# A change to a kernel

A Trainium2 kernel in raw Bass. Each change is traced through the code before it is run; then its result is given, and at the end why.

## The kernel

This version passes the check below. Parts that the changes do not touch are left out, as marked.

~~~python
from contextlib import ExitStack
import concourse.bass as bass
from concourse import mybir
P = 128
F32 = mybir.dt.float32
I32 = mybir.dt.int32
BF16 = mybir.dt.bfloat16
ALU = mybir.AluOpType
ACT = mybir.ActivationFunctionType
AX = mybir.AxisListType
ds = bass.ds
CHUNKS_PER_GROUP = 7
LAG = 5
EPS = 1e-5
def gnn_moe(nc, x, src_t, dst_t, dst_first, wgt_t, w_nbr, w_own, bias, Wr, br, ln_g, ln_b, W1, b1, W2, b2, out):
    D = x.shape[1]
    NT = x.shape[0] // P
    N = 3125
    NROW = NT * P
    NCH = src_t.shape[1]
    CG = CHUNKS_PER_GROUP
    NG = NCH // CG
    NIT = NG // 2
    E = b1.shape[0]
# ... lines 25 to 30 stand in the diff
    TRASH = NROW
    assert NCH == 2 * NIT * CG and NT == TG * NTG and KD == 2 and MT % 4 == 0
    assert LAG + 2 < NIT < NT + LAG
    ctx = ExitStack()
    with ctx:
        def sb(name, cols, dt=F32, parts=P):
            return ctx.enter_context(nc.sbuf_tensor(name, [parts, cols], dt))
        def bank(name, n=1):
            return ctx.enter_context(nc.psum_tensor(name, [P, n, 512], F32))
        def sem(name):
# ... lines 41 to 48 stand in the diff
        def early(cols):
            cut[0] += cols
            assert cut[0] <= E * KH * D
            return w2_sb[:, cut[0] - cols:cut[0]]
        agg_t = early(KD * AW)
# ... lines 54 to 77 stand in the diff
        eps_sb = sb("eps_sb", 1)
        bias_sb = sb("bias_sb", D)
        br_sb = sb("br_sb", E)
        wr_sb = sb("wr_sb", KD * E)
        lng_sb, lnb_sb = sb("lng_sb", KD * E), sb("lnb_sb", KD * E)
        stat = sb("stat", 2 * TG * 6)
        mv = sb("mv", NT * 2)
# ... lines 85 to 93 stand in the diff
        slot_i = sb("slot_i", 2 * NT, I32)
        part_i = sb("part_i", 4 * NT, I32)
# ... lines 96 to 121 stand in the diff
        least_ready = sem("least_ready")
        edge_tables, bad_summed, bad_ready = sem("edge_tables"), sem("bad_summed"), sem("bad_ready")
        gathered = [sem(f"gathered{k}") for k in range(2 * CG)]
        staged = [sem(f"staged{k}") for k in range(2)]
        s_ready, group_done, group_added = sem("s_ready"), sem("group_done"), sem("group_added")
        r_gathered = [sem(f"r_gathered{k}") for k in range(CG)]
        r_staged, r_s, r_done, r_added, r_shift = (
            sem("r_staged"), sem("r_s"), sem("r_done"), sem("r_added"), sem("r_shift"))
# ... lines 130 to 133 left out
        z_ready, stat2, var2, std2, rstd2, zn_scale, zn_ready, zn_out = (
            sem("z_ready"), sem("stat2"), sem("var2"), sem("std2"), sem("rstd2"), sem("zn_scale"), sem("zn_ready"),
            sem("zn_out"))
        z_tr, z_copied, logit_done, logit_added = (
            sem("z_tr"), sem("z_copied"), sem("logit_done"), sem("logit_added"))
        carried, pool_carried = sem("carried"), sem("pool_carried")
# ... lines 140 to 151 stand in the diff
        @block.sync
        def _(sp):
            for g in range(NTG):
# ... lines 155 to 158 left out
            sp.dma_start(wown_sb.rearrange("p (k n) -> p k n", k=KD),
                         w_own.rearrange("(k p) n -> p k n", p=P)).then_inc(small_in, 16)
            sp.dma_start(bias_sb[:, :], bias.rearrange("(a n) -> a n", a=1).to_broadcast([P, D])
                         ).then_inc(small_in, 16)
            sp.dma_start(br_sb[:, :], br.rearrange("(a n) -> a n", a=1).to_broadcast([P, E])
                         ).then_inc(small_in, 16)
# ... lines 165 to 193 stand in the diff
                        sp.wait_ge(group_done, 2 * i + half + 1)
                        stage(2 * i + 2 + half, half)
                if tile:
# ... lines 197 to 210 stand in the diff
            n = 0
            for t, v in ((ident, 0.0), (lower, 1.0), (ones, 1.0), (eps_sb, EPS)):
                pool.memset(t[:, :], v).then_inc(pool_step, 1)
# ... lines 214 to 226 left out
            pool.iota(node_id[:, :], [[P, NT]], base=1, channel_multiplier=1,
                      allow_small_or_imprecise_dtypes=True).then_inc(consts_ready, 1)
            pool.iota(trash_id[:, :], [[1, 1]], base=TRASH + 1, channel_multiplier=1,
                      allow_small_or_imprecise_dtypes=True).then_inc(consts_ready, 1)
            pool.iota(early_g[:, NG:2 * NG], [[P, NIT], [0, 2]], base=(1 - LAG) * P, channel_multiplier=0,
                      allow_small_or_imprecise_dtypes=True).then_inc(least_ready, 1)
            def gather(to, at, done):
                pool.indirect_dma_start(out=to, out_offset=None, in_=xn_dram,
                                        in_offset=bass.IndirectOffsetOnAxis(ap=at, axis=0)).then_inc(done, 16)
            pool.wait_ge(xn_out, 16 * NTG)
            pool.wait_ge(bad_ready, 1)
            bad = pool.value_load(bad_i[0:1, 0:1], min_val=0, max_val=1)
            with pool.If(bad):
                with pool.Fori(0, NT) as w:
                    with pool.Fori(0, NG) as g:
                        pool.wait_ge(r_done, w * NG + g + 1)
                        pool.dma_start(r_stage[:, :], src_t[:, ds(g * CG, CG)]).then_inc(r_staged, 16)
# ... lines 244 to 261 left out
            def rows(a, k):
                if not (isinstance(a, int) and a < 4):
                    pool.wait_ge(m_tr, a - 3)
                pool.tensor_copy(gat_stage[:, k:k + 1], slot_idx[:, ds(a, 1)]).then_inc(m_staged, 1)
                pool.wait_ge(m_staged, a + 1)
                pool.sem_inc(pool_carried, 1)
                pool.indirect_dma_start(
# ... lines 269 to 275 stand in the diff
                if not (isinstance(a, int) and a == 0):
                    pool.wait_ge(m_sum, 16 * a)
# ... lines 278 to 297 stand in the diff
            def step(ins):
# ... lines 299 to 316 stand in the diff
            step(dve.tensor_reduce(n_bad[:, 1:2], early_g[:, 0:NG], AX.X, ALU.add))
            step(dve.tensor_tensor(n_bad[:, 0:1], n_bad[:, 0:1], n_bad[:, 1:2], ALU.add))
            dve.tensor_scalar(n_bad[:, 2:3], n_bad[:, 0:1], -1.0, float(NCH + NG), ALU.mult, ALU.add
                              ).then_inc(edge_tables, 1)
            dve.wait_ge(bad_summed, 1)
# ... lines 322 to 353 stand in the diff
                    s = half * CG + k
                    last = dve.tensor_scalar(S[:, s * P:(s + 1) * P], iota_f[:, :], table[:, ds(c0 + k, 1)],
                                             wgt_sb[:, ds(c0 + k, 1)], ALU.is_equal, ALU.mult)
                last.then_inc(done, 1)
# ... lines 358 to 361 left out
            with dve.If(bad):
                dve.sem_inc(r_added, 1)
                dve.sem_inc(r_shift, 1)
                with dve.Fori(0, NT) as w:
                    with dve.Fori(0, NG) as g:
                        dve.wait_ge(r_done, w * NG + g + 1)
                        dve.wait_ge(r_shift, w + 1)
                        one_hots(rest, g * CG, 0, r_s)
# ... lines 370 to 384 stand in the diff
                dve.wait_ge(nbr_done, t + 1)
                dve.tensor_tensor(at, at, ps_o[:, 0, 0:D], ALU.add).then_inc(half_sum, 1)
                dve.wait_ge(half_sum, t + 1)
                dve.tensor_tensor(at, at, bias_sb[:, :], ALU.add).then_inc(x1_ready, 1)
# ... lines 389 to 394 left out
            def z_of(t):
                dve.wait_ge(std1, t + 1)
                dve.reciprocal(rs2[:, 0:1], rs2[:, 0:1]).then_inc(rstd1, 1)
                dve.wait_ge(rstd1, t + 1)
# ... lines 399 to 409 stand in the diff
            def zn_scale_of(t):
                dve.wait_ge(std2, t + 1)
                dve.reciprocal(rs2[:, 1:2], rs2[:, 1:2]).then_inc(rstd2, 1)
# ... lines 413 to 419 left out
            def iteration(i, chunks, norm, tile):
                if norm:
                    own_norm_of(i - LAG)
                if tile:
                    x1_of(i - LAG - 1)
                if chunks:
                    if not (isinstance(i, int) and i == 0):
                        dve.wait_ge(group_done, 2 * i - 1)
                    one_hots(rel, i * (2 * CG), 0, s_ready)
                if tile:
                    z_of(i - LAG - 1)
                if chunks:
                    if not (isinstance(i, int) and i == 0):
                        dve.wait_ge(group_done, 2 * i)
                    one_hots(rel, i * (2 * CG) + CG, 1, s_ready)
                if tile:
                    zn_scale_of(i - LAG - 1)
                if chunks:
                    for half in range(2):
                        g = 2 * i + half
                        base = dve.value_load(first_sb[0:1, ds(g, 1)], min_val=0, max_val=NROW)
                        dve.wait_ge(group_done, g + 1)
                        if not (isinstance(g, int) and g == 0):
                            dve.wait_ge(group_added, g)
                        sums(base, half, group_added)
                if tile:
                    logits_of(i - LAG - 1)
# ... lines 447 to 494 left out
            cnt, start, tiles, upto, tbase, off = per_e
# ... lines 496 to 510 left out
            for k, mask in enumerate((m1, m2)):
# ... lines 512 to 514 left out
                at = slot_i[:, k * NT:(k + 1) * NT]
                dve.tensor_scalar(part_i[:, 2 * k * NT:(2 * k + 1) * NT], at, 7, None, ALU.arith_shift_right)
                step(dve.tensor_scalar(part_i[:, (2 * k + 1) * NT:(2 * k + 2) * NT], at, P - 1, None, ALU.bitwise_and))
            step(dve.tensor_copy(place[:, :], part_i[:, :]))
            step(dve.tensor_scalar(tile_e[:, :], iota_f[:, 0:MT], tbase[:, 1:2], None, ALU.is_ge))
# ... lines 520 to 547 stand in the diff
                    if n == 0 and not (isinstance(a, int) and a == 0):
# ... lines 549 to 584 stand in the diff
                act.wait_ge(group_added, 2 * t + 2 * LAG)
                act.activation(tile_t[:, 0:KD * P].rearrange("p (k n) -> p k n", k=KD),
                               agg_v[:, :, ds(t * P, P)], ACT.Copy).then_inc(agg_copied, 1)
                act.wait_ge(own_tr, t + 1)
                act.activation(tile_t[:, KD * P:2 * KD * P], ps_t[:, 0, 0:KD * P], ACT.Copy).then_inc(own_copied, 1)
            def iteration(i, norm, tile):
                t = i - LAG - 1
                if tile:
                    act.wait_ge(var1, t + 1)
                    act.activation(rs2[:, 0:1], mv2[:, 1:2], ACT.Sqrt, bias=eps_sb[:, :]).then_inc(std1, 1)
                if norm:
                    copies(i - LAG)
                if tile:
                    act.wait_ge(var2, t + 1)
                    act.activation(rs2[:, 1:2], mv2[:, 3:4], ACT.Sqrt, bias=eps_sb[:, :]).then_inc(std2, 1)
# ... lines 600 to 611 stand in the diff
                iteration(i, True, True)
            def last_copies(t):
# ... lines 614 to 626 left out
            def scaled(a, k):
                e = act.value_load(tile_ei[0:1, ds(a, 1)], min_val=0, max_val=E - 1)
                act.wait_ge(m_tr, a + 1)
                if not (isinstance(a, int) and a < 2):
                    act.wait_ge(m_h, 2 * a - 2)
                for d in range(KD):
                    last = act.activation(xe_t[:, (k * KD + d) * P:(k * KD + d + 1) * P],
                                          ps_t[:, 0, d * P:(d + 1) * P], ACT.Identity,
                                          bias=lnb_sb[:, ds(e + d * E, 1)], scale=lng_sb[:, ds(e + d * E, 1)])
# ... lines 636 to 654 stand in the diff
            pe.wait_ge(consts_ready, 7)
            pe.matmul(ps_l[:, 0, 0:1], ones[:, :], n_bad[:, 2:3], start=True, stop=True).then_inc(bad_summed, 1)
            pe.wait_ge(small_in, 7 * 16)
            def products(half, rows_in, count, ready, count_s, free, count_f, done):
                for k in range(CG):
# ... lines 660 to 665 left out
                    for d in range(KD):
                        last = pe.matmul(ps_agg[:, 2 * half + d, 0:P], G[:, s * D + d * P:s * D + (d + 1) * P],
# ... lines 668 to 678 left out
            def group(i, half):
                first = isinstance(i, int) and i == 0
                products(half, gathered, 16 * i + 16, s_ready, 2 * i + half + 1,
                         group_added, None if first else 2 * i + half - 1, group_done)
            def own_transpose(t):
# ... lines 684 to 686 left out
                for d in range(KD):
                    last = pe.transpose(ps_t[:, 0, d * P:(d + 1) * P], one_tile[:, d * P:(d + 1) * P], ident[:, :])
                last.then_inc(own_tr, 1)
            def node_product(t):
# ... lines 691 to 694 left out
                for j, w in ((0, wnbr_sb), (1, wown_sb)):
                    for d in range(KD):
                        last = pe.matmul(ps_o[:, 0, 0:D], tile_t[:, (j * KD + d) * P:(j * KD + d + 1) * P],
                                         w[:, d * D:(d + 1) * D], start=(j + d == 0), stop=(j + d == KD))
                last.then_inc(nbr_done, 1)
            def z_transpose(t):
# ... lines 701 to 703 left out
                for d in range(KD):
                    last = pe.transpose(ps_l[:, 0, d * P:(d + 1) * P], zt[:, d * P:(d + 1) * P], ident[:, :])
                last.then_inc(z_tr, 1)
            def logits_of(t):
# ... lines 708 to 710 left out
                for d in range(KD):
                    last = pe.matmul(ps_l[:, 1, 0:E], z_t[:, d * P:(d + 1) * P], wr_sb[:, d * E:(d + 1) * E],
                                     start=(d == 0), stop=(d == KD - 1))
                last.then_inc(logit_done, 1)
            def iteration(i, chunks, norm, tile):
                if norm:
                    own_transpose(i - LAG)
                if chunks:
                    group(i, 0)
                if norm:
                    node_product(i - LAG)
                if tile:
                    z_transpose(i - LAG - 1)
                if chunks:
                    group(i, 1)
                if tile:
                    logits_of(i - LAG - 1)
# ... lines 728 to 734 left out
            with pe.Fori(NIT, NT + LAG) as i:
                iteration(i, False, True, True)
            iteration(NT + LAG, False, False, True)
# ... lines 738 to 761 stand in the diff
                    pe.wait_ge(m_xt, a)
                for d in range(KD):
                    last = pe.transpose(ps_t[:, 0, d * P:(d + 1) * P], xe[:, k * D + d * P:k * D + (d + 1) * P],
                                        ident[:, :])
                last.then_inc(m_tr, 1)
            def layer1(a, k, e):
# ... lines 768 to 789 stand in the diff
                    pe.wait_ge(m_gelu, 2 * a + n + 1)
                    if not (isinstance(a, int) and a == 0):
                        pe.wait_ge(m_htc, 2 * a - 1 + n)
                    for j in range(4):
                        last = pe.transpose(ps_ht[:, n, j * P:(j + 1) * P],
# ... lines 795 to 797 left out
            def tile(a, k, rows_ahead):
                if rows_ahead is not None:
                    rows_t(a + 1, (k + 1) % 4, rows_ahead)
                layer1(a, k % 2, expert(a))
                if not (isinstance(a, int) and a == 0):
                    layer2(a - 1, expert(a - 1))
# ... lines 804 to 815 stand in the diff
    import concourse.bacc as bacc
    from concourse.bass_utils import run_bass_kernel_spmd
    n, d = x.shape
    rows = -(-n // P) * P
    per_it = 2 * CHUNKS_PER_GROUP * P
    edges = -(-len(src) // per_it) * per_it
    experts, _, hidden = L0_ffn_W1.shape
# ... lines 823 to 825 left out
    arrays = {
# ... lines 827 to 832 left out
        "Wr": np.ascontiguousarray(np.asarray(L0_ffn_Wr).reshape(-1, P, experts).transpose(1, 0, 2).reshape(P, -1)),
        "br": np.asarray(L0_ffn_br),
# ... lines 835 to 844 stand in the diff
    args = [nc.dram_tensor(k, v.shape, mybir.dt.from_np(v.dtype), kind="ExternalInput").ap()
            for k, v in arrays.items()]
# ... lines 847 to 850 left out
~~~

## The check

Each version is built for the chip and then run in the instruction-level simulator with its race detector on. The run must end, and the outputs must be finite and agree with the reference within bounds. A version can fail by a data race, a semaphore race, a deadlock, NaN or inf, wrong values, a read of memory that it has not written, or a refusal by the build. The simulator fills memory that was never written with NaN and refuses most reads of bytes that still belong to an earlier tile.

## Change 1, to the kernel above

~~~diff
--- before.py
+++ after.py
@@ -25,6 +25,7 @@
     H = b1.shape[1]
     KD, KH = D // P, H // P
     MT = (2 * N + E * (P - 1)) // P
+    SURE = 2 * N // P // 4 * 4
     TG = 5
     NTG = NT // TG
     AW = NROW + P
@@ -41,8 +42,6 @@
             return ctx.enter_context(nc.semaphore(name))
         xn_dram = nc.dram_tensor("xn_dram", [NROW, D], F32).ap()
         ex_dram = nc.dram_tensor("ex_dram", [NROW + P, D], F32).ap()
-        b1s_dram = nc.dram_tensor("b1s_dram", [3, E * H], BF16).ap()
-        b2s_dram = nc.dram_tensor("b2s_dram", [3, E * D], BF16).ap()
         w1_sb = sb("w1_sb", E * KD * H)
         w2_sb = sb("w2_sb", E * KH * D)
         cut = [0]
@@ -54,24 +53,31 @@
         agg_v = agg_t.rearrange("p (k n) -> p k n", k=KD)
         xs = early(NT * D)
         wnbr_sb, wown_sb = early(KD * D), early(KD * D)
-        xg_stage = early(TG * D)
-        b1s_sb = sb("b1s_sb", E * H, BF16, 3)
-        b2s_sb = sb("b2s_sb", E * D, BF16, 3)
+        b2_sb = sb("b2_sb", E * D)
+        b1_sb = sb("b1_sb", E * H)
+        cut_b = [0]
+        def early_b(cols):
+            cut_b[0] += cols
+            assert cut_b[0] <= E * H
+            return b1_sb[:, cut_b[0] - cols:cut_b[0]]
+        S = early_b(2 * CG * P)
+        wgt_sb = early_b(NCH)
+        rel = early_b(NCH)
+        rest = early_b(NCH)
+        inside = early_b(NCH)
+        one_tile = early_b(D)
+        tile_t = early_b(2 * KD * P)
+        zt, zn, z_t = early_b(D), early_b(D), early_b(KD * P)
+        xg_stage = [early_b(TG * D), early(TG * D)]
         G = sb("G", 2 * CG * D)
-        S = sb("S", 2 * CG * P)
         dst_sb = sb("dst_sb", NCH, I32)
         first_sb = sb("first_sb", NG, I32)
-        wgt_sb = sb("wgt_sb", NCH)
-        rel = sb("rel", NCH)
-        rest = sb("rest", NCH)
-        inside = sb("inside", NCH)
         early_g = sb("early_g", 2 * NG)
         idx_stage, r_stage = sb("idx_stage", 2 * CG, I32), sb("r_stage", CG, I32)
         n_bad = sb("n_bad", 3)
         good = sb("good", 1)
         bad_i = sb("bad_i", 1, I32)
         ident, iota_f, ones, lower = sb("ident", P), sb("iota_f", P), sb("ones", P), sb("lower", P)
-        ones3 = sb("ones3", P, BF16, 3)
         iota_e, iota_e8 = sb("iota_e", NT * E), sb("iota_e8", NT * E)
         node_id = sb("node_id", NT)
         trash_id = sb("trash_id", 1)
@@ -85,9 +91,6 @@
         rstd = sb("rstd", NT)
         mv2, rs2 = sb("mv2", 4), sb("rs2", 2)
         nmr = sb("nmr", 1)
-        one_tile = sb("one_tile", D)
-        tile_t = sb("tile_t", 2 * KD * P)
-        zt, zn, z_t = sb("zt", D), sb("zn", D), sb("z_t", KD * P)
         logit = sb("logit", NT * E)
         small = [sb(f"small{i}", NT * E) for i in range(7)]
         per = [sb(f"per{i}", NT) for i in range(10)]
@@ -96,26 +99,23 @@
         place = sb("place", 4 * NT)
         per_e = [sb(f"per_e{i}", E) for i in range(6)]
         cnt_i = sb("cnt_i", 2 * E, I32)
-        hot_row, hot_tile = sb("hot_row", 2 * P), sb("hot_tile", 2 * 2 * MT)
+        hot_row, hot_tile = G[:, 0:2 * TG * P], G[:, 2 * TG * P:2 * TG * P + 4 * TG * MT]
         tok = sb("tok", 2 * MT)
         slot_idx = sb("slot_idx", MT, I32)
         tile_e, tile_ei = sb("tile_e", MT), sb("tile_ei", MT, I32)
+        tile_used, last_tile = sb("tile_used", MT, I32), sb("last_tile", 1, I32)
         gat_stage, sca_stage = sb("gat_stage", 4, I32), sb("sca_stage", 2, I32)
         hid, hid_t, xe, xe_t = G[:, 0:H], G[:, H:2 * H], G[:, 2 * H:2 * H + 4 * D], G[:, 2 * H + 4 * D:2 * H + 6 * D]
-        y = sb("y", 2 * D)
-        bpart = sb("bpart", 2 * (E * H // P))
-        bsplit = sb("bsplit", 3 * (E * H // P), BF16)
-        b2part = sb("b2part", 2 * (E * D // P))
-        b2split = sb("b2split", 3 * (E * D // P), BF16)
+        y = sb("y", 3 * D)
         ps_agg = bank("ps_agg", 4)
         ps_t = bank("ps_t")
         ps_o = bank("ps_o")
         ps_l = bank("ps_l", 2)
         ps_h, ps_ht = ps_agg[:, 0:2, :], ps_agg[:, 2:4, :]
         x_in = [sem(f"x_in{g}") for g in range(NTG)]
-        edges_in, small_in, w1_in, w2_in = sem("edges_in"), sem("small_in"), sem("w1_in"), sem("w2_in")
-        parts_in, parts_out, parts_back = sem("parts_in"), sem("parts_out"), sem("parts_back")
-        consts_ready, ones3_ready = sem("consts_ready"), sem("ones3_ready")
+        edges_in, small_in = sem("edges_in"), sem("small_in")
+        w1_in, w2_in, b1_in, b2_in = sem("w1_in"), sem("w2_in"), sem("b1_in"), sem("b2_in")
+        consts_ready = sem("consts_ready")
         dve_step, pool_step = sem("dve_step"), sem("pool_step")
         var_ready, std_ready = sem("var_ready"), sem("std_ready")
         xn_ready, xn_out = sem("xn_ready"), sem("xn_out")
@@ -140,12 +140,13 @@
         trash_zero, trash_out = sem("trash_zero"), sem("trash_out")
         shifted, exp_ready, masks_ready, ranks_ready = (
             sem("shifted"), sem("exp_ready"), sem("masks_ready"), sem("ranks_ready"))
-        hot_ready, hot_used, slots_ready = sem("hot_ready"), sem("hot_used"), sem("slots_ready")
+        hot_eq, hot_ids, hot_ready, hot_used, slots_ready = (
+            sem("hot_eq"), sem("hot_ids"), sem("hot_ready"), sem("hot_used"), sem("slots_ready"))
         m_staged, m_sstaged = sem("m_staged"), sem("m_sstaged")
         m_gath = [sem(f"m_gath{k}") for k in range(4)]
         m_tr, m_xt, m_h, m_gelu, m_ht, m_htc, m_y, m_yw = (
             sem("m_tr"), sem("m_xt"), sem("m_h"), sem("m_gelu"), sem("m_ht"), sem("m_htc"), sem("m_y"), sem("m_yw"))
-        m_sum = sem("m_sum")
+        m_sum, m_hb, m_yb = sem("m_sum"), sem("m_hb"), sem("m_yb")
         x_v = x.rearrange("(g t p) d -> g p t d", g=NTG, p=P)
         xn_v = xn_dram.rearrange("(g t p) d -> g p t d", g=NTG, p=P)
         block = ctx.enter_context(nc.Block())
@@ -165,29 +166,24 @@
             sp.dma_start(wr_sb[:, :], Wr).then_inc(small_in, 16)
             sp.dma_start(lng_sb[:, :], ln_g).then_inc(small_in, 16)
             sp.dma_start(lnb_sb[:, :], ln_b).then_inc(small_in, 16)
-            sp.dma_start(bpart[:, 0:E * H // P], b1.rearrange("e (q n) -> (e q) n", q=P // E)).then_inc(parts_in, 16)
-            sp.dma_start(b2part[:, 0:E * D // P], b2.rearrange("e (q n) -> (e q) n", q=P // E)).then_inc(parts_in, 16)
             for g in range(NTG):
                 sp.wait_ge(xn_ready, g + 1)
-                sp.dma_start(xn_v[g], xg_stage.rearrange("p (t d) -> p t d", t=TG)).then_inc(xn_out, 16)
+                sp.dma_start(xn_v[g], xg_stage[g % 2].rearrange("p (t d) -> p t d", t=TG)).then_inc(xn_out, 16)
             def stage(g, half):
                 sp.dma_start(idx_stage[:, half * CG:(half + 1) * CG], src_t[:, ds(g * CG, CG)]
                              ).then_inc(staged[half], 16)
             stage(0, 0)
             stage(1, 1)
-            for e in range(E):
-                sp.dma_start(w1_sb[:, e * KD * H:(e + 1) * KD * H], W1[:, e, :]).then_inc(w1_in, 16)
+            sp.dma_start(b2_sb[:, :], b2.rearrange("(a e) n -> a (e n)", a=1).to_broadcast([P, E * D])
+                         ).then_inc(b2_in, 16)
             sp.wait_ge(trash_zero, 1)
             sp.dma_start(ex_dram[TRASH:TRASH + P, :], y[:, 0:D]).then_inc(trash_out, 16)
             sp.dma_start(out[TRASH:TRASH + P, :], y[:, 0:D]).then_inc(trash_out, 16)
-            sp.wait_ge(parts_out, 6 * 16)
-            sp.dma_start(b1s_sb[:, :], b1s_dram).then_inc(parts_back, 16)
-            sp.dma_start(b2s_sb[:, :], b2s_dram).then_inc(parts_back, 16)
             def store(t):
                 sp.wait_ge(x1_ready, t + 1)
                 sp.dma_start(out[ds(t * P, P), :], xs[:, ds(t * D, D)]).then_inc(x1_out, 16)
                 sp.wait_ge(zn_ready, t + 1)
-                sp.dma_start(ex_dram[ds(t * P, P), :], zn[:, :]).then_inc(zn_out, 16)
+                sp.dma_start(ex_dram[ds(t * P, P), :], zn).then_inc(zn_out, 16)
             def iteration(i, chunks, tile):
                 if chunks:
                     for half in range(2):
@@ -197,14 +193,26 @@
                     store(i - LAG - 1)
             with sp.Fori(0, LAG + 1) as i:
                 iteration(i, True, False)
-            with sp.Fori(LAG + 1, NIT - 1) as i:
+            with sp.Fori(LAG + 1, LAG + 1 + E * KD) as i:
+                iteration(i, True, True)
+                sp.dma_start(w1_sb[:, ds((i - LAG - 1) * H, H)], W1[:, ds((i - LAG - 1) * H, H)]).then_inc(w1_in, 16)
+            with sp.Fori(LAG + 1 + E * KD, NIT - 1) as i:
                 iteration(i, True, True)
             with sp.Fori(NIT - 1, NT + LAG + 1) as i:
                 iteration(i, False, True)
             sp.wait_ge(x1_out, 16 * NT)
+            sp.wait_ge(zn_out, 16 * NT)
             sp.wait_ge(nbr_done, NT)
-            for e in range(E):
-                sp.dma_start(w2_sb[:, e * KH * D:(e + 1) * KH * D], W2[:, e, :]).then_inc(w2_in, 16)
+            sp.wait_ge(logit_done, NT)
+            def weights_of(e):
+                if not (isinstance(e, int) and e == 0):
+                    sp.wait_ge(b1_in, 16 * e)
+                    sp.wait_ge(w2_in, 16 * e)
+                sp.dma_start(b1_sb[:, ds(e * H, H)], b1[ds(e, 1), :].to_broadcast([P, H])).then_inc(b1_in, 16)
+                sp.dma_start(w2_sb[:, ds(e * (KH * D), KH * D)], W2[:, ds(e * (KH * D), KH * D)]).then_inc(w2_in, 16)
+            weights_of(0)
+            with sp.Fori(1, E) as e:
+                weights_of(e)
             sp.wait_ge(trash_out, 32)
         @block.gpsimd
         def _(pool):
@@ -269,7 +277,7 @@
                     out=xe[:, k * D:(k + 1) * D], out_offset=None, in_=ex_dram,
                     in_offset=bass.IndirectOffsetOnAxis(ap=gat_stage[:, k:k + 1], axis=0),
                 ).then_inc(m_gath[k], 16)
-            def add_rows(a, k):
+            def add_rows(a, k, b):
                 pool.tensor_copy(sca_stage[:, k:k + 1], slot_idx[:, ds(a, 1)]).then_inc(m_sstaged, 1)
                 pool.wait_ge(m_sstaged, a + 1)
                 pool.wait_ge(m_yw, a + 1)
@@ -278,20 +286,29 @@
                 pool.sem_inc(pool_carried, 1)
                 pool.indirect_dma_start(
                     out=out, out_offset=bass.IndirectOffsetOnAxis(ap=sca_stage[:, k:k + 1], axis=0),
-                    in_=y[:, k * D:(k + 1) * D], in_offset=None, compute_op=ALU.add,
+                    in_=y[:, b * D:(b + 1) * D], in_offset=None, compute_op=ALU.add,
                 ).then_inc(m_sum, 16)
+            def used(a):
+                return pool.value_load(tile_used[0:1, a:a + 1], min_val=0, max_val=1)
             for a in range(4):
                 rows(a, a)
             for a in range(4):
                 rows(a + 4, a)
-                add_rows(a, a % 2)
-            with pool.Fori(1, MT // 4 - 1) as i:
+                add_rows(a, a % 2, a % 2)
+            with pool.Fori(1, SURE // 4 - 1) as i:
                 for k in range(4):
                     rows(4 * i + (k + 4), k)
-                    add_rows(4 * i + k, k % 2)
-            for a in range(MT - 4, MT):
-                add_rows(a, a % 2)
-            pool.wait_ge(m_sum, 16 * MT)
+                    add_rows(4 * i + k, k % 2, k % 2)
+            for a in range(SURE - 4, MT):
+                if a + 4 < MT:
+                    with pool.If(used(a + 4)):
+                        rows(a + 4, a % 4)
+                if a < SURE:
+                    add_rows(a, a % 2, 2 if a == SURE - 1 else a % 2)
+                else:
+                    with pool.If(used(a)):
+                        add_rows(a, a % 2, 2)
+            pool.wait_ge(m_sum, 16 * pool.value_load(last_tile[0:1, 0:1], min_val=SURE, max_val=MT - 1) + 16)
         @block.vector
         def _(dve):
             steps = [0]
@@ -299,18 +316,16 @@
                 steps[0] += 1
                 ins.then_inc(dve_step, 1)
                 dve.wait_ge(dve_step, steps[0])
-            dve.memset(ones3[:, :], 1.0).then_inc(ones3_ready, 1)
-            step(dve.memset(agg_t, 0.0))
             dve.wait_ge(edges_in, 48)
-            step(dve.tensor_tensor(rel[:, :].rearrange("p (g k) -> p g k", k=CG),
+            step(dve.tensor_tensor(rel.rearrange("p (g k) -> p g k", k=CG),
                                    dst_sb[:, :].rearrange("p (g k) -> p g k", k=CG),
                                    first_sb[:, :].rearrange("p (g k) -> p g k", k=1).to_broadcast([P, NG, CG]),
                                    ALU.subtract))
-            dve.tensor_scalar(inside[:, :], rel[:, :], 0.0, None, ALU.is_ge)
-            step(dve.tensor_scalar(rest[:, :], rel[:, :], float(P), None, ALU.is_lt))
-            step(dve.tensor_tensor(inside[:, :], inside[:, :], rest[:, :], ALU.mult))
-            dve.tensor_copy(rest[:, :], dst_sb[:, :])
-            dve.tensor_reduce(n_bad[:, 0:1], inside[:, :], AX.X, ALU.add)
+            dve.tensor_scalar(inside, rel, 0.0, None, ALU.is_ge)
+            step(dve.tensor_scalar(rest, rel, float(P), None, ALU.is_lt))
+            step(dve.tensor_tensor(inside, inside, rest, ALU.mult))
+            dve.tensor_copy(rest, dst_sb[:, :])
+            dve.tensor_reduce(n_bad[:, 0:1], inside, AX.X, ALU.add)
             dve.wait_ge(consts_ready, 7)
             dve.wait_ge(least_ready, 1)
             step(dve.tensor_tensor(early_g[:, 0:NG], first_sb[:, :], early_g[:, NG:2 * NG], ALU.is_ge))
@@ -322,32 +337,32 @@
             dve.tensor_scalar(good[:, :], ps_l[:, 0, 0:1], 0.0, None, ALU.is_equal)
             step(dve.tensor_scalar(bad_i[:, :], ps_l[:, 0, 0:1], 1.0, None, ALU.min))
             dve.sem_inc(bad_ready, 1)
-            for g in range(NTG):
+            def row_stats(g):
                 dve.wait_ge(x_in[g], 16)
+                o = g % 2 * TG * 6
                 for t in range(TG):
-                    last = dve.bn_stats(stat[:, t * 6:t * 6 + 6], xs[:, (g * TG + t) * D:(g * TG + t + 1) * D])
+                    last = dve.bn_stats(stat[:, o + t * 6:o + t * 6 + 6],
+                                        xs[:, (g * TG + t) * D:(g * TG + t + 1) * D])
                 step(last)
                 for t in range(TG):
-                    last = dve.bn_aggr(mv[:, 2 * (g * TG + t):2 * (g * TG + t) + 2], stat[:, t * 6:t * 6 + 6])
+                    last = dve.bn_aggr(mv[:, 2 * (g * TG + t):2 * (g * TG + t) + 2], stat[:, o + t * 6:o + t * 6 + 6])
                 last.then_inc(var_ready, 1)
-                dve.wait_ge(var_ready, g + 1)
+            row_stats(0)
+            for g in range(NTG):
+                if g + 1 < NTG:
+                    if g:
+                        dve.wait_ge(var_ready, g)
+                    row_stats(g + 1)
                 dve.wait_ge(std_ready, g + 1)
                 step(dve.reciprocal(rstd[:, g * TG:(g + 1) * TG], rstd[:, g * TG:(g + 1) * TG]))
-                if g:
-                    dve.wait_ge(xn_out, 16 * g)
+                if g > 1:
+                    dve.wait_ge(xn_out, 16 * (g - 1))
                 for t in range(TG):
                     c = g * TG + t
-                    last = dve.tensor_scalar(xg_stage[:, t * D:(t + 1) * D], xs[:, c * D:(c + 1) * D],
+                    last = dve.tensor_scalar(xg_stage[g % 2][:, t * D:(t + 1) * D], xs[:, c * D:(c + 1) * D],
                                              mv[:, 2 * c:2 * c + 1], rstd[:, c:c + 1], ALU.subtract, ALU.mult)
                 last.then_inc(xn_ready, 1)
-            dve.wait_ge(parts_in, 32)
-            for part, split, n in ((bpart, bsplit, E * H // P), (b2part, b2split, E * D // P)):
-                a, b = part[:, 0:n], part[:, n:2 * n]
-                step(dve.tensor_copy(split[:, 0:n], a))
-                step(dve.tensor_tensor(b, a, split[:, 0:n], ALU.subtract))
-                step(dve.tensor_copy(split[:, n:2 * n], b))
-                step(dve.tensor_tensor(a, b, split[:, n:2 * n], ALU.subtract))
-                dve.tensor_copy(split[:, 2 * n:3 * n], a).then_inc(parts_in, 1)
+            step(dve.memset(agg_t, 0.0))
             dve.wait_ge(small_in, 7 * 16)
             def one_hots(table, c0, half, done):
                 for k in range(CG):
@@ -370,15 +385,15 @@
                         dve.wait_ge(r_done, w * NG + g + 2)
                         dve.wait_ge(r_added, w * NG + g + 1)
                         sums(w * P, 0, r_added)
-                    dve.tensor_scalar(rest[:, :], rest[:, :], float(-P), None, ALU.add).then_inc(r_shift, 1)
+                    dve.tensor_scalar(rest, rest, float(-P), None, ALU.add).then_inc(r_shift, 1)
                 dve.wait_ge(r_added, NT * NG + 1)
-            dve.tensor_scalar(wgt_sb[:, :], wgt_sb[:, :], good[:, 0:1], None, ALU.mult)
+            dve.tensor_scalar(wgt_sb, wgt_sb, good[:, 0:1], None, ALU.mult)
             step(dve.tensor_scalar(first_sb[:, :], first_sb[:, :], float(-NROW), good[:, 0:1], ALU.add, ALU.mult))
             step(dve.tensor_scalar(first_sb[:, :], first_sb[:, :], float(NROW), None, ALU.add))
             def own_norm_of(t):
                 if not (isinstance(t, int) and t == 0):
                     dve.wait_ge(own_tr, t)
-                dve.tensor_scalar(one_tile[:, :], xs[:, ds(t * D, D)], mv[:, ds(2 * t, 1)], rstd[:, ds(t, 1)],
+                dve.tensor_scalar(one_tile, xs[:, ds(t * D, D)], mv[:, ds(2 * t, 1)], rstd[:, ds(t, 1)],
                                   ALU.subtract, ALU.mult).then_inc(own_norm, 1)
             def x1_of(t):
                 at = xs[:, ds(t * D, D)]
@@ -399,11 +414,11 @@
                 if not (isinstance(t, int) and t == 0):
                     dve.wait_ge(z_tr, t)
                     dve.wait_ge(zn_ready, t)
-                dve.tensor_scalar(zt[:, :], xs[:, ds(t * D, D)], mv2[:, 0:1], rs2[:, 0:1],
+                dve.tensor_scalar(zt, xs[:, ds(t * D, D)], mv2[:, 0:1], rs2[:, 0:1],
                                   ALU.subtract, ALU.mult).then_inc(z_ready, 1)
                 dve.wait_ge(z_ready, t + 1)
                 dve.sem_inc(carried, 1)
-                dve.bn_stats(stat[:, 6:12], zt[:, :]).then_inc(stat2, 1)
+                dve.bn_stats(stat[:, 6:12], zt).then_inc(stat2, 1)
                 dve.wait_ge(stat2, t + 1)
                 dve.sem_inc(carried, 1)
                 dve.bn_aggr(mv2[:, 2:4], stat[:, 6:12]).then_inc(var2, 1)
@@ -520,28 +535,48 @@
             for e in range(2, E):
                 step(dve.scalar_tensor_tensor(out=tile_e[:, :], in0=iota_f[:, 0:MT], scalar=tbase[:, e:e + 1],
                                               in1=tile_e[:, :], op0=ALU.is_ge, op1=ALU.add))
+            dve.tensor_scalar(tile_used[:, :], iota_f[:, 0:MT], upto[:, E - 1:E], None, ALU.is_lt)
+            dve.tensor_scalar(last_tile[:, :], upto[:, E - 1:E], -1.0, None, ALU.add)
             step(dve.tensor_copy(tile_ei[:, :], tile_e[:, :]))
-            def slots_of(t, first):
+            def per_tile(v, t0, n):
+                return v[:, ds(t0, TG)].rearrange("p (t a) -> p t a", a=1).to_broadcast([P, TG, n])
+            def iotas(n):
+                return iota_f[:, 0:n].rearrange("p (a n) -> p a n", a=1).to_broadcast([P, TG, n])
+            def slots_of(g, first):
                 for k, wv in enumerate((w1v, w2v)):
                     if not first:
-                        dve.wait_ge(hot_used, 2 * t + k - 1)
-                    o = k * 2 * MT
-                    dve.tensor_scalar(hot_row[:, k * P:(k + 1) * P], iota_f[:, :],
-                                      place[:, ds((2 * k + 1) * NT + t, 1)], None, ALU.is_equal)
-                    dve.tensor_scalar(hot_tile[:, o:o + MT], iota_f[:, 0:MT], place[:, ds(2 * k * NT + t, 1)],
-                                      tokv[:, ds(t, 1)], ALU.is_equal, ALU.mult)
-                    dve.tensor_scalar(hot_tile[:, o + MT:o + 2 * MT], iota_f[:, 0:MT],
-                                      place[:, ds(2 * k * NT + t, 1)], wv[:, ds(t, 1)], ALU.is_equal, ALU.mult
-                                      ).then_inc(hot_ready, 1)
+                        dve.wait_ge(hot_used, 2 * g + k - 1)
+                    rows3 = hot_row[:, k * TG * P:(k + 1) * TG * P].rearrange("p (t n) -> p t n", t=TG)
+                    both = hot_tile[:, 2 * k * TG * MT:2 * (k + 1) * TG * MT].rearrange(
+                        "p (t a n) -> p t a n", t=TG, a=2)
+                    ids3, wgt3 = both[:, :, 0, :], both[:, :, 1, :]
+                    dve.tensor_tensor(wgt3, iotas(MT), per_tile(place, g * TG + 2 * k * NT, MT), ALU.is_equal
+                                      ).then_inc(hot_eq, 1)
+                    dve.tensor_tensor(rows3, iotas(P), per_tile(place, g * TG + (2 * k + 1) * NT, P), ALU.is_equal)
+                    dve.wait_ge(hot_eq, 2 * g + k + 1)
+                    dve.tensor_tensor(ids3, wgt3, per_tile(tokv, g * TG, MT), ALU.mult).then_inc(hot_ids, 1)
+                    dve.wait_ge(hot_ids, 2 * g + k + 1)
+                    dve.tensor_tensor(wgt3, wgt3, per_tile(wv, g * TG, MT), ALU.mult).then_inc(hot_ready, 1)
             slots_of(0, True)
-            with dve.Fori(1, NT) as t:
-                slots_of(t, False)
-            dve.wait_ge(hot_used, 2 * NT)
+            with dve.Fori(1, NTG) as g:
+                slots_of(g, False)
+            dve.wait_ge(hot_used, 2 * NTG)
             step(dve.tensor_copy(tok[:, :], ps_o[:, 0, 0:2 * MT]))
             step(dve.tensor_scalar(tile_e[:, :], tok[:, 0:MT], 0.0, trash_id[:, :], ALU.is_equal, ALU.mult))
             step(dve.scalar_tensor_tensor(out=tile_e[:, :], in0=tile_e[:, :], scalar=-1.0, in1=tok[:, 0:MT],
                                           op0=ALU.add, op1=ALU.add))
             dve.tensor_copy(slot_idx[:, :], tile_e[:, :]).then_inc(slots_ready, 1)
+            def expert(a):
+                return dve.value_load(tile_ei[0:1, ds(a, 1)], min_val=0, max_val=E - 1)
+            def add_b1(a):
+                e = expert(a)
+                dve.wait_ge(b1_in, e * 16 + 16)
+                for n in range(2):
+                    dve.wait_ge(m_h, 2 * a + n + 1)
+                    if n == 0 and not (isinstance(a, int) and a == 0):
+                        dve.wait_ge(m_ht, 2 * a)
+                    dve.tensor_tensor(hid[:, n * 512:(n + 1) * 512], ps_h[:, n, :],
+                                      b1_sb[:, ds(e * H + n * 512, 512)], ALU.add).then_inc(m_hb, 1)
             def hidden_copy(a):
                 for n in range(2):
                     dve.wait_ge(m_ht, 2 * a + n + 1)
@@ -549,36 +584,46 @@
                         dve.wait_ge(m_y, a)
                     dve.tensor_copy(hid_t[:, n * 512:(n + 1) * 512], ps_ht[:, n, :]).then_inc(m_htc, 1)
             def weigh(a, k):
+                at = y[:, k * D:(k + 1) * D]
+                e = expert(a)
                 dve.wait_ge(m_y, a + 1)
                 if not (isinstance(a, int) and a < 2):
-                    dve.wait_ge(m_sum, 16 * a - 16)
-                dve.tensor_scalar(y[:, k * D:(k + 1) * D], ps_o[:, 0, 0:D], tok[:, ds(a + MT, 1)], None, ALU.mult
-                                  ).then_inc(m_yw, 1)
+                    dve.wait_ge(m_sum, 16 * a if k == 2 else 16 * a - 16)
+                dve.tensor_tensor(at, ps_o[:, 0, 0:D], b2_sb[:, ds(e * D, D)], ALU.add).then_inc(m_yb, 1)
+                dve.wait_ge(m_yb, a + 1)
+                dve.tensor_scalar(at, at, tok[:, ds(a + MT, 1)], None, ALU.mult).then_inc(m_yw, 1)
+            def used(a):
+                return dve.value_load(tile_used[0:1, a:a + 1], min_val=0, max_val=1)
             dve.wait_ge(trash_out, 32)
+            dve.wait_ge(b2_in, 16)
+            add_b1(0)
             hidden_copy(0)
+            add_b1(1)
             weigh(0, 0)
             hidden_copy(1)
-            weigh(1, 1)
-            with dve.Fori(1, MT // 2) as i:
+            with dve.Fori(1, SURE // 2) as i:
                 for k in range(2):
+                    add_b1(2 * i + k)
+                    weigh(2 * i + (k - 1), (k + 1) % 2)
                     hidden_copy(2 * i + k)
-                    weigh(2 * i + k, k)
+            for a in range(SURE, MT):
+                with dve.If(used(a)):
+                    add_b1(a)
+                    weigh(a - 1, 2)
+                    hidden_copy(a)
+            weigh(dve.value_load(last_tile[0:1, 0:1], min_val=SURE, max_val=MT - 1), 2)
         @block.scalar
         def _(act):
             act.dma_start(dst_sb[:, :], dst_t).then_inc(edges_in, 16)
-            act.dma_start(wgt_sb[:, :], wgt_t).then_inc(edges_in, 16)
+            act.dma_start(wgt_sb, wgt_t).then_inc(edges_in, 16)
             act.dma_start(first_sb[:, :], dst_first.to_broadcast([P, NG])).then_inc(edges_in, 16)
             act.wait_ge(consts_ready, 1)
+            act.activation(rs2[:, 0:1], eps_sb[:, :], ACT.Sqrt)
             for g in range(NTG):
                 act.wait_ge(var_ready, g + 1)
                 v = mv[:, 2 * g * TG:2 * (g + 1) * TG]
                 act.activation(rstd[:, g * TG:(g + 1) * TG], v[:, 1:2 * TG:2], ACT.Sqrt, bias=eps_sb[:, :]
                                ).then_inc(std_ready, 1)
-            act.wait_ge(parts_in, 34)
-            for split, dram, n in ((bsplit, b1s_dram, E * H // P), (b2split, b2s_dram, E * D // P)):
-                for j in range(3):
-                    act.dma_start(dram[j:j + 1, :].rearrange("a (p n) -> (a p) n", p=P),
-                                  split[:, j * n:(j + 1) * n]).then_inc(parts_out, 16)
             def copies(t):
                 if not (isinstance(t, int) and t == 0):
                     act.wait_ge(nbr_done, t)
@@ -600,12 +645,12 @@
                     act.wait_ge(zn_scale, t + 1)
                     if not (isinstance(t, int) and t == 0):
                         act.wait_ge(zn_out, 16 * t)
-                    act.activation(zn[:, :], zt[:, :], ACT.Identity, bias=nmr[:, 0:1], scale=rs2[:, 1:2]
+                    act.activation(zn, zt, ACT.Identity, bias=nmr[:, 0:1], scale=rs2[:, 1:2]
                                    ).then_inc(zn_ready, 1)
                     act.wait_ge(z_tr, t + 1)
                     if not (isinstance(t, int) and t == 0):
                         act.wait_ge(logit_done, t)
-                    act.activation(z_t[:, :], ps_l[:, 0, 0:KD * P], ACT.Copy).then_inc(z_copied, 1)
+                    act.activation(z_t, ps_l[:, 0, 0:KD * P], ACT.Copy).then_inc(z_copied, 1)
             iteration(LAG, True, False)
             iteration(LAG + 1, True, True)
             with act.Fori(LAG + 2, NIT) as i:
@@ -636,19 +681,24 @@
                 last.then_inc(m_xt, 1)
             def gelu(a):
                 for n in range(2):
-                    act.wait_ge(m_h, 2 * a + n + 1)
-                    if n == 0 and not (isinstance(a, int) and a == 0):
-                        act.wait_ge(m_ht, 2 * a)
-                    act.activation(hid[:, n * 512:(n + 1) * 512], ps_h[:, n, :], ACT.Gelu).then_inc(m_gelu, 1)
+                    act.wait_ge(m_hb, 2 * a + n + 1)
+                    half = hid[:, n * 512:(n + 1) * 512]
+                    act.activation(half, half, ACT.Gelu).then_inc(m_gelu, 1)
+            def used(a):
+                return act.value_load(tile_used[0:1, a:a + 1], min_val=0, max_val=1)
             scaled(0, 0)
             scaled(1, 1)
             gelu(0)
-            with act.Fori(1, MT // 2) as i:
+            with act.Fori(1, SURE // 2) as i:
                 scaled(2 * i, 0)
                 gelu(2 * i - 1)
                 scaled(2 * i + 1, 1)
                 gelu(2 * i)
-            gelu(MT - 1)
+            for a in range(SURE, MT):
+                with act.If(used(a)):
+                    scaled(a, a % 2)
+                    gelu(a - 1)
+            gelu(act.value_load(last_tile[0:1, 0:1], min_val=SURE, max_val=MT - 1))
         @block.tensor
         def _(pe):
             pe.wait_ge(edge_tables, 1)
@@ -738,24 +788,26 @@
             pe.wait_ge(masks_ready, 1)
             pe.matmul(ps_l[:, 0, 0:NT * E], lower[:, :], small[3][:, :], start=True, stop=True)
             pe.matmul(ps_l[:, 1, 0:NT * E], ones[:, :], small[3][:, :], start=True, stop=True).then_inc(ranks_ready, 1)
-            def slots_of(t, first, final):
+            def slots_of(g, first, final):
                 for k in range(2):
-                    pe.wait_ge(hot_ready, 2 * t + k + 1)
-                    pe.matmul(ps_o[:, 0, 0:2 * MT], hot_row[:, k * P:(k + 1) * P],
-                              hot_tile[:, k * 2 * MT:(k + 1) * 2 * MT], start=(first and k == 0),
-                              stop=(final and k == 1), skip_group_check=True).then_inc(hot_used, 1)
+                    pe.wait_ge(hot_ready, 2 * g + k + 1)
+                    for j in range(TG):
+                        c = k * TG + j
+                        last = pe.matmul(ps_o[:, 0, 0:2 * MT], hot_row[:, c * P:(c + 1) * P],
+                                         hot_tile[:, c * 2 * MT:(c + 1) * 2 * MT], start=(first and c == 0),
+                                         stop=(final and c == 2 * TG - 1), skip_group_check=True)
+                    last.then_inc(hot_used, 1)
             pe.wait_ge(half_sum, NT)
             slots_of(0, True, False)
-            with pe.Fori(1, NT - 1) as t:
-                slots_of(t, False, False)
-            slots_of(NT - 1, False, True)
+            with pe.Fori(1, NTG - 1) as g:
+                slots_of(g, False, False)
+            slots_of(NTG - 1, False, True)
             pe.wait_ge(slots_ready, 1)
-            pe.wait_ge(w1_in, 16 * E)
-            pe.wait_ge(w2_in, 16 * E)
-            pe.wait_ge(parts_back, 32)
-            pe.wait_ge(ones3_ready, 1)
+            pe.wait_ge(w1_in, 16 * E * KD)
             def expert(a):
                 return pe.value_load(tile_ei[0:1, ds(a, 1)], min_val=0, max_val=E - 1)
+            def used(a):
+                return pe.value_load(tile_used[0:1, a:a + 1], min_val=0, max_val=1)
             def rows_t(a, k, n):
                 pe.wait_ge(m_gath[k], n)
                 if not (isinstance(a, int) and a == 0):
@@ -768,22 +820,21 @@
                 pe.wait_ge(m_xt, a + 1)
                 for n in range(2):
                     if not (isinstance(a, int) and a == 0):
-                        pe.wait_ge(m_gelu, 2 * a - 1 + n)
-                    pe.matmul(ps_h[:, n, :], ones3[:, :], b1s_sb[:, ds(e * H + n * 512, 512)], start=True, stop=False)
+                        pe.wait_ge(m_hb, 2 * a - 1 + n)
                     for d in range(KD):
                         last = pe.matmul(ps_h[:, n, :], xe_t[:, (k * KD + d) * P:(k * KD + d + 1) * P],
                                          w1_sb[:, ds(e * (KD * H) + d * H + n * 512, 512)],
-                                         start=False, stop=(d == KD - 1))
+                                         start=(d == 0), stop=(d == KD - 1))
                     last.then_inc(m_h, 1)
             def layer2(a, e):
                 if not (isinstance(a, int) and a == 0):
-                    pe.wait_ge(m_yw, a)
-                pe.matmul(ps_o[:, 0, 0:D], ones3[:, :], b2s_sb[:, ds(e * D, D)], start=True, stop=False)
+                    pe.wait_ge(m_yb, a)
+                pe.wait_ge(w2_in, e * 16 + 16)
                 for j in range(KH):
                     if j % 4 == 0:
                         pe.wait_ge(m_htc, 2 * a + j // 4 + 1)
                     last = pe.matmul(ps_o[:, 0, 0:D], hid_t[:, j * P:(j + 1) * P],
-                                     w2_sb[:, ds(e * (KH * D) + j * D, D)], start=False, stop=(j == KH - 1))
+                                     w2_sb[:, ds(e * (KH * D) + j * D, D)], start=(j == 0), stop=(j == KH - 1))
                 last.then_inc(m_y, 1)
             def hidden_t(a):
                 for n in range(2):
@@ -804,12 +855,22 @@
                 hidden_t(a)
             for a in range(4):
                 tile(a, a, 32 if a == 3 else 16)
-            with pe.Fori(1, MT // 4 - 1) as i:
+            with pe.Fori(1, SURE // 4 - 1) as i:
                 for k in range(4):
                     tile(4 * i + k, k, 16 * i + (32 if k == 3 else 16))
-            for k in range(4):
-                tile(MT - 4 + k, k, None if k == 3 else 4 * MT)
-            layer2(MT - 1, expert(MT - 1))
+            for a in range(SURE - 4, SURE - 1):
+                tile(a, a % 4, 16 * ((a + 1) // 4) + 16)
+            for a in range(SURE - 1, MT):
+                if a + 1 < MT:
+                    with pe.If(used(a + 1)):
+                        rows_t(a + 1, (a + 1) % 4, 16 * ((a + 1) // 4) + 16)
+                if a < SURE:
+                    tile(a, a % 4, None)
+                else:
+                    with pe.If(used(a)):
+                        tile(a, a % 4, None)
+            last = pe.value_load(last_tile[0:1, 0:1], min_val=SURE, max_val=MT - 1)
+            layer2(last, expert(last))
 def kernel(x, src, dst, edge_weight, L0_gnn_w_nbr, L0_gnn_w_own, L0_gnn_bias, L0_ffn_Wr, L0_ffn_br, L0_ffn_ln_g,
            L0_ffn_ln_b, L0_ffn_W1, L0_ffn_b1, L0_ffn_W2, L0_ffn_b2):
     import numpy as np
@@ -835,10 +896,10 @@
         "ln_g": np.ascontiguousarray(np.asarray(L0_ffn_ln_g).reshape(experts, -1, P).transpose(2, 1, 0).reshape(P, -1)),
         "ln_b": np.ascontiguousarray(np.asarray(L0_ffn_ln_b).reshape(experts, -1, P).transpose(2, 1, 0).reshape(P, -1)),
         "W1": np.ascontiguousarray(np.asarray(L0_ffn_W1).reshape(experts, -1, P, hidden).transpose(2, 0, 1, 3)
-                                   .reshape(P, experts, -1)),
+                                   .reshape(P, -1)),
         "b1": np.asarray(L0_ffn_b1),
         "W2": np.ascontiguousarray(np.asarray(L0_ffn_W2).reshape(experts, -1, P, d).transpose(2, 0, 1, 3)
-                                   .reshape(P, experts, -1)),
+                                   .reshape(P, -1)),
         "b2": np.asarray(L0_ffn_b2),
     }
     nc = bacc.Bacc("TRN2", target_bir_lowering=False, num_devices=1)
~~~

### Trace

1. Hunks in diff order.
   - Constants: SURE. The bf16 bias splits and their DRAM tensors go.
   - SBUF: b2_sb and b1_sb are new. S, wgt_sb, rel, rest, inside, one_tile, tile_t, zt, zn, z_t and `xg_stage[0]` move into b1_sb. `xg_stage[1]` lies in w2_sb, the hot tables lie in G, y has three slots, and tile_used and last_tile are new.
   - Semaphores: b1_in, b2_in, hot_eq, hot_ids, m_hb and m_yb are added; parts_* and ones3_ready go.
   - SP: two-slot xn stores, W1 in 16 pieces, and b1/W2 per expert.
   - Pool: conditional tail and third y slot.
   - DVE: row_stats one group ahead, batched slots_of, add_b1, new weigh, tail.
   - ACT: early Sqrt, in-place Gelu, tail.
   - PE: batched slots_of, no bias matmuls, tail.
   - Host: W1 and W2 flattened.

2. Shapes. The code shows KD=2, so D=256, and the halves of 512 give H=1024, KH=8. E is not printed; E=8 gives MT=(6250+1016)//128=56, which satisfies `MT % 4 == 0`. SURE=48, NT=25, NTG=5. NIT is below 30; 28 is a plausible value, giving NCH=392, NG=56.

3. Do the early pools fit? early: 6656+6400+1024+1280=15360 of 16384. early_b: 1792+4*392+256+512+512+256+1280=6176 of 8192. Both asserts hold.

4. SBUF total. w1, w2, b2, b1 and G take 16384+16384+2048+8192+3584=46592 columns, 186368 bytes. The small tensors come to about 5254 columns, 21016 bytes. The sum is 207384 bytes, against about 208 KiB (212992) usable per the Trainium skill's SBUF page. It fits, with about 5.5 KiB over, less any padding.

5. Is b1_sb overwritten while its tenants live? SP waits `x1_out`, `zn_out`, `nbr_done` and `logit_done` at full counts. S and tile_t were read by PE before nbr_done NT; one_tile before own_tr, which feeds ACT's copies and then the node products; zt before zn_ready and z_tr; zn by the stores counted in zn_out; z_t before logit_done. `xg_stage[0]` was stored before Pool's `wait_ge(xn_out, 16 * NTG)`, which precedes every gather. Closed.

6. b1_in and w2_in are waited at intermediate counts by DVE and PE (`e * 16 + 16`). `weights_of(e)` waits for both at 16*e before issuing, so at most one DMA per semaphore is in flight. w1_in has 16 DMAs in flight, but its only wait is for the total, 256. Closed.

7. row_stats. stat has two halves of 30 columns. At g=1 DVE waits var_ready 1, then row_stats(2) overwrites half 0, whose bn_aggr has finished. mv of group g is read after `std_ready, g + 1`, which ACT raised after `var_ready, g + 1`. Closed.

8. xn staging. DVE writes `xg_stage[g % 2]`, then `last.then_inc(xn_ready, 1)`. SP: `sp.wait_ge(xn_ready, g + 1)`, then a DMA with `.then_inc(xn_out, 16)`. DVE now has `if g > 1: dve.wait_ge(xn_out, 16 * (g - 1))`.
   - g=0: slot 0, xn_ready=1, SP issues store 0.
   - g=1: slot 1, no xn_out wait, xn_ready=2, SP issues store 1.
   - g=2: DVE waits xn_out >= 16, then overwrites slot 0.

   Does 16 mean that store 0 landed? Nothing waits for store 0 before store 1 is issued: SP waits only xn_ready, and DVE reaches xn_ready=2 with no wait on xn_out. Both stores post to one semaphore. The Trainium skill's DMA page states that engines finish independently, that completion is not FIFO per issuing engine, and that two DMAs in flight sharing one semaphore can let such a wait pass early. For example, 15 increments of store 0 and one of store 1 make 16. DVE would then overwrite slot 0 while store 0 still reads part of it.
   - g=3: `wait_ge(xn_out, 32)` with stores 1 and 2 possibly in flight has the same form; g=4 with 48 too.

   The old wait `16 * g` before every g>0 allowed only one store in flight. This suspicion stays open as a fault: the count can be met by different increments.

9. Could another chain order store 0 before store 1? `row_stats` waits x_in, which comes from loads. std_ready comes from ACT, which waits consts_ready and then var_ready. Neither depends on xn_out. Being on one SP queue does not order completions. Elsewhere the code gives overlapping DMAs separate semaphores (`staged[half]`, `gathered[k]`, `m_gath[k]`) wherever an intermediate count is waited. The finding stands.

10. Hot tables. They take 1280+1120=2400 of G's 3584 columns; earlier readers ended by the group_done waits. Tables at c=k*TG+j match between DVE and PE. Reuse waits `hot_used, 2 * g + k - 1`, exactly the use by g-1. The final wait is 10. hot_eq and hot_ids order the in-place products. Only c=0 of g=0 starts the bank. Closed.

11. Tile pipeline, first trips. PE: layer1(0), then hidden_t(0) after gelu(0). DVE: add_b1(0), hidden_copy(0), add_b1(1) waiting m_ht 2, weigh(0) waiting m_y 1, hidden_copy(1). PE tile 1: layer1 waits m_hb 1 and 2, layer2(0) waits m_htc 1 and 2, hidden_t(1) follows. Tile 2: layer2(1) needs m_yb 1, raised by weigh(0). No cycle appears. ps_h is reused after m_hb and ps_o after m_yb. `tensor_tensor` takes one PSUM input and one SBUF input, which is legal.

12. Tail. The number of used tiles is at least ceil(6250/128)=49, so last_tile>=48=SURE, and use is a prefix. Pool rows(48) runs at a=44; PE waits 16*12+16=208 on m_gath[0], the 13th gather there. DVE weigh(47,2) matches add_rows(47,1,2). Slot 2 waits m_sum 16*a, so the previous add has ended. The last gelu, layer2 and weigh use last_tile. How `upto` is formed is left out; its use as cumulative tiles is consistent.

13. ACT's early Sqrt writes rs2, which ACT itself rewrites before DVE reads it after std1. b2_sb is guarded by b2_in 16. b1_sb is guarded by b1_in. Host flattening keeps the columns at e*KD*H and e*KH*D. Closed.

14. Ranking. The only fault found is step 8, met early in the run on every input: DVE's xn_out wait at g=2 is not tied to store 0. Its consequence would be an overwrite of a staging slot, but the first thing to report is the ambiguous wait. The forecast is a semaphore race. The remaining doubt is whether the detector treats same-queue stores as ordered.

Verdict before the run: it fails with a semaphore race (chance of passing: 24 in 100).

### Result

The version failed with a semaphore race.

~~~text
SemaphoreRace: DVE (I-1103) waits for semaphore $117 xn_out >= 16, which can be met by SP (I-65) (incremented it to 16) and also by SP (I-67) (incremented it to 32): on hardware the wait may pass after either.
~~~

## Trying a fix

Step 8 found this fault: the message's `xn_out >= 16` is DVE's wait at g=2, SP (I-65) is store 0, raising the count to 16, and SP (I-67) is store 1, raising it to 32. Each staging slot needs its own count.

~~~diff
--- before.py
+++ after.py
@@ -119,5 +119,5 @@
         dve_step, pool_step = sem("dve_step"), sem("pool_step")
         var_ready, std_ready = sem("var_ready"), sem("std_ready")
-        xn_ready, xn_out = sem("xn_ready"), sem("xn_out")
+        xn_ready, xn_out = sem("xn_ready"), [sem(f"xn_out{k}") for k in range(2)]
         least_ready = sem("least_ready")
         edge_tables, bad_summed, bad_ready = sem("edge_tables"), sem("bad_summed"), sem("bad_ready")
@@ -169,5 +169,5 @@
             for g in range(NTG):
                 sp.wait_ge(xn_ready, g + 1)
-                sp.dma_start(xn_v[g], xg_stage[g % 2].rearrange("p (t d) -> p t d", t=TG)).then_inc(xn_out, 16)
+                sp.dma_start(xn_v[g], xg_stage[g % 2].rearrange("p (t d) -> p t d", t=TG)).then_inc(xn_out[g % 2], 16)
             def stage(g, half):
                 sp.dma_start(idx_stage[:, half * CG:(half + 1) * CG], src_t[:, ds(g * CG, CG)]
@@ -242,5 +242,6 @@
                 pool.indirect_dma_start(out=to, out_offset=None, in_=xn_dram,
                                         in_offset=bass.IndirectOffsetOnAxis(ap=at, axis=0)).then_inc(done, 16)
-            pool.wait_ge(xn_out, 16 * NTG)
+            for k in range(2):
+                pool.wait_ge(xn_out[k], 16 * ((NTG + 1 - k) // 2))
             pool.wait_ge(bad_ready, 1)
             bad = pool.value_load(bad_i[0:1, 0:1], min_val=0, max_val=1)
@@ -357,5 +358,5 @@
                 step(dve.reciprocal(rstd[:, g * TG:(g + 1) * TG], rstd[:, g * TG:(g + 1) * TG]))
                 if g > 1:
-                    dve.wait_ge(xn_out, 16 * (g - 1))
+                    dve.wait_ge(xn_out[g % 2], 16 * (g // 2))
                 for t in range(TG):
                     c = g * TG + t
~~~

DVE waits for 16, 16 and 32 at g=2, 3 and 4 on the slot's own semaphore. Its next store follows that wait through `xn_ready`, so only one store per semaphore is in flight. Pool waits for 48 and 32, which cover five stores. One semaphore more should fit, since the change dropped several. The risks are a left-out use of `xn_out` and a second fault in the new tail or bias path. Chance of passing: 83 in 100.

The patched version passed the check.

The run confirms that the build, the race detector and the values accept one semaphore per slot; the patched version was not run on a chip. The patch cures the fault and gives up nothing: both slots and the two stores in flight stay. The forecast's "since the change dropped several" misleads: the change drops four semaphores (three `parts_*` and `ones3_ready`) and adds six, `b1_in` to `m_yb`, so its net is two more, and the patch makes three.

## Why change 1 failed

The deciding rule is in the message and in the Trainium skill's DMA page: while a later DMA on the same semaphore, issued with no wait for the earlier one, may be in flight, an intermediate count does not show that the earlier DMA landed. Before the change, `if g:` with `dve.wait_ge(xn_out, 16 * g)` kept one store in flight.

A chip could be harmed (not run): some engines may finish store 1 while another still reads slot 0 for store 0, and DVE would overwrite those rows of `xn_dram`'s source.

The trace in hindsight. The forecast of the failure was right. Steps 8 and 9 decided it and hold. Recounted: 15360 and 6176 columns in the early pools, 2400 hot-table columns, 208 on `m_gath[0]`. Steps 2 to 4 rest on a guessed E=8 and NIT=28, the 2400 of step 10 on the same E (through MT=56), and step 12 on the left-out lines that form `upto`. The result settles the closing doubt of step 14: the checker does not treat two stores of the same queue as ordered for this wait. The patched version passed, so no second fault that the check can see lay behind the first.

To carry over. When a staging buffer goes from one slot to two, check whether its DMAs, now two in flight, still share one semaphore that is waited at an intermediate count. Either give each slot its own semaphore, with waits counted per slot, or issue the later DMA only after a wait for the earlier one's full count, which keeps just one in flight, or wait for the total of all DMAs that can have been issued on it by then, as the only wait on `w1_in` does.
